# A change to a kernel

A Trainium2 kernel in raw Bass. Each change is traced through the code before it is run; then its result is given, and at the end why.

## The inputs

From the reference program:

~~~python
kernel_name = 'mk_decoder_postln_d1_seqx_r4_e5bc86'
~~~

The reference program's inputs, by name, type and shape:

~~~text
x: float32 [4, 512, 512]
ctx_1024: float32 [4, 512, 256]
L0_attn_wq: float32 [512, 2048]
L0_attn_wk: float32 [512, 2048]
L0_attn_wv: float32 [512, 2048]
L0_attn_conv_q_w: float32 [2048, 4]
L0_attn_conv_k_w: float32 [2048, 4]
L0_attn_conv_v_w: float32 [2048, 4]
L0_attn_A_log: float32 [16]
L0_attn_dt_bias: float32 [2048]
L0_attn_proxy_w: float32 [128, 128]
L0_attn_unc_w: float32 [512, 64]
L0_attn_head_embed: float32 [16, 4]
L0_attn_mlp_w1: float32 [8, 32]
L0_attn_mlp_b1: float32 [32]
L0_attn_mlp_w2: float32 [32, 32]
L0_attn_mlp_b2: float32 [32]
L0_attn_bb_w: float32 [32]
L0_attn_bb_b: float32 [1]
L0_attn_bd_w: float32 [32]
L0_attn_bd_b: float32 [1]
L0_attn_lam_w: float32 [32]
L0_attn_lam_b: float32 [1]
L0_attn_ab_w: float32 [32]
L0_attn_ab_b: float32 [1]
L0_attn_ad_w: float32 [32]
L0_attn_ad_b: float32 [1]
L0_attn_g1_w: float32 [512, 128]
L0_attn_g2_w: float32 [128, 2048]
L0_attn_g2_b: float32 [2048]
L0_attn_onorm_w: float32 [128]
L0_attn_wo: float32 [2048, 512]
L0_xattn_in_proj_w: float32 [512, 256]
L0_xattn_conv_w: float32 [512, 4]
L0_xattn_conv_b: float32 [512]
L0_xattn_x_proj_w: float32 [48, 512]
L0_xattn_dt_proj_w: float32 [512, 16]
L0_xattn_dt_proj_b: float32 [512]
L0_xattn_A_log: float32 [512, 16]
L0_xattn_D: float32 [512]
L0_ffn_Wg: float32 [1408, 512]
L0_ffn_Wu: float32 [1408, 512]
L0_ffn_Wd: float32 [512, 1408]
L0_ffn_Wr: float32 [8, 512]
L0_ffn_Ag: float32 [8, 16, 512]
L0_ffn_Bg: float32 [8, 1408, 16]
L0_ffn_Au: float32 [8, 16, 512]
L0_ffn_Bu: float32 [8, 1408, 16]
L0_ffn_Ad: float32 [8, 16, 1408]
L0_ffn_Bd: float32 [8, 512, 16]
~~~

## The kernel

This version passes the check below. Parts that the changes do not touch are left out, as marked.

~~~python
import math
from contextlib import ExitStack
import concourse.bass as bass
from concourse import mybir
F32 = mybir.dt.float32
I32 = mybir.dt.int32
ALU = mybir.AluOpType
ACT = mybir.ActivationFunctionType
AX_X = mybir.AxisListType.X
P = 128
B, T, D = 4, 512, 512
DC = D // P
TT = T // P
H = 16
BINS = 64
HID = 32
EPS = 1e-6
NORM_EPS = 1e-5
LEVELS = 7
DI, DS, DR, CTX = 512, 16, 16, 256
# ... lines 21 to 28 left out
P_K, P_V, P_Q = 0, 1, 2
SLOW, FAST = 0, 1
NEG_K, QUERY = 0, 1
PAIRS = 2 * TT
C_G2B, C_BIAS1, C_DECAY = 12, 13, 14
UNITS = H * B
FINE = 5
BW = 32
HB = BW // 2
# ... lines 38 to 41 left out
S_K, S_V, S_VH, S_ERR = range(4)
# ... lines 43 to 47 left out
def compact(ap, h):
    return ap.rearrange("p x (s h) -> p x s h", h=h)
def sums_of(level, rates=slice(0, 2)):
# ... lines 51 to 57 left out
    def has(self, ahead):
        return 0 <= self.n + ahead < UNITS
    def due(self, ahead, per, count):
        return per * (self.n + ahead) + count
    def head_due(self, ahead, per, count):
        return per * ((self.n + ahead) // B) + count
    def head(self, ahead):
        return (self.n + ahead) // B
    def batch(self, ahead):
        return (self.n + ahead) % B
    def ring(self, ahead, size):
        return (self.n + ahead) % size
def need(engine, semaphore, value):
    if value > 0:
        engine.wait_ge(semaphore, value)
# ... lines 73 to 75 left out
def attn_stage(nc, io):
    with ExitStack() as ctx:
        def sb(name, shape, dt=F32):
            return ctx.enter_context(nc.sbuf_tensor("a_" + name, shape, dt))
        spent = io.setdefault("spent", [])
        def sem(name):
            spent.append(ctx.enter_context(nc.semaphore("a_" + name)))
            return spent[-1]
        pb = ctx.enter_context(nc.psum_tensor("a_pb", [P, 8, 512], F32))
        sum_w = sb("sum_w", [P, P + SUMS])
# ... lines 86 to 94 stand in the diff
        x_t = io["shared"]
        g_t = sb("g_t", [P, B * T])
        head_cols = sb("head_cols", [P, H + 1, 15])
        w1_diag = sb("w1_diag", [TT * 4, P])
# ... lines 99 to 105 left out
        taps = sb("taps", [P, 3, 4])
# ... lines 107 to 109 left out
        acc = sb("acc", [P, 3, T])
# ... lines 111 to 114 left out
        junk = sb("junk", [P, 2, TT, P])
        gram = sb("gram", [P, TT, 2, BW])
        dots = sb("dots", [P, TT, 2])
        vvh = sb("vvh", [P, TT])
# ... lines 119 to 124 stand in the diff
        feats_t = sb("feats_t", [TT * 4, P])
# ... lines 126 to 138 left out
        nq = sb("nq", [P, 2, 2, 2, T])
        ks = sb("ks", [P, 2, 2, T])
        apt_fine = sb("apt_fine", [P, PAIRS, 2, BW])
        apt = sb("apt", [P, 2, PAIRS, P])
# ... lines 143 to 151 left out
        state = sb("state", [P, 2, P])
# ... lines 153 to 169 stand in the diff
        r_psum = pb[:, RU, 0:2 * P].rearrange("p (r t) -> p r t", r=2)
# ... lines 171 to 173 left out
        o_psum = r_psum[:, SLOW]
# ... lines 175 to 178 left out
        x_psum = pb[:, INV, PAIRS * HB:2 * PAIRS * HB].rearrange("p (i t) -> p i t", i=PAIRS)
# ... lines 180 to 192 left out
        def fine_psum(level):
            return pb[:, level % 2, 0:2 * PAIRS * HB].rearrange("p (i k t) -> p i k t", i=PAIRS, k=2)
        def lo_hi(pair):
            lo = slice(2 * BW * pair, 2 * BW * pair + BW)
            return lo, slice(lo.stop, lo.stop + BW)
        def block_of(g):
# ... lines 199 to 205 stand in the diff
            sem("v_turned"), sem("v_kept"), sem("vhat"), sem("v_squared"), sem("vh_squared"))
        err_ready, vvh_ready, err_squared = sem("err_ready"), sem("vvh_ready"), sem("err_squared")
        gram_sum, gram_kept, dots_ready = sem("gram_sum"), sem("gram_kept"), sem("dots_ready")
# ... lines 209 to 223 left out
        kt_sum, kt_ready, r_sum, r0_ready, r_ready = (
# ... lines 225 to 232 stand in the diff
        const_in, zeroed, soft, bias_sum, bias_kept = (
# ... lines 234 to 254 left out
        with nc.Block() as block:
            @block.sync
            def _(sp):
# ... lines 258 to 260 left out
                def slot(s):
# ... lines 262 to 295 left out
                        rows_of(R_QUERY, 48)
# ... lines 297 to 304 stand in the diff
                            sp.dma_start(g2[:], io["g2"][s.head(-3) + 1]).then_inc(g2_in, 16)
                    if s.has(3) and s.batch(3) == B - 1 and s.n + 3 < UNITS - 1:
                        for i, landed in ((P_K, wk_in), (P_V, wv_in)):
                            hold(projected, s.due(3, 3, i + 1))
                            sp.dma_start(w_qkv[:, i], io["w_qkv"][s.head(3) + 1][:, i]).then_inc(landed, 16)
                sp.dma_start(w_qkv[:, P_K], io["w_qkv"][0][:, P_K]).then_inc(wk_in, 16)
# ... lines 311 to 313 left out
                for dst, src in ((small[:], "small"), (sum_w[:], "sum_w"), (proxy[:], "proxy"), (eye[:], "eye"),
# ... lines 315 to 317 left out
                    sp.dma_start(dst, io[src]).then_inc(const_in, 16)
                sp.dma_start(w_qkv[:, P_Q], io["w_qkv"][0][:, P_Q]).then_inc(wq_in, 16)
# ... lines 320 to 322 left out
                over_units(slot)
# ... lines 324 to 330 stand in the diff
            @block.tensor
            def _(pe):
                def project(s, ahead, i, k):
                    b = s.batch(ahead)
# ... lines 335 to 440 left out
                def recur_odd(s, c):
                    m2, chunk = s.ring(-1, 2), slice(c * P, (c + 1) * P)
                    pe.wait_ge(u_ready, s.due(-1, TT, c + 1))
                    if c == 0:
                        pe.wait_ge(apt_spread, s.due(-1, 1, 1))
# ... lines 446 to 456 stand in the diff
                        pe.wait_ge(kt_ready, s.due(-1, TT - 1, c + 1))
                        need(pe, state_ready, s.due(-1, TT - 1, c))
                        for rate in (SLOW, FAST):
                            mm = nc.tensor.matmul(s_psum[:, rate], kt_sb[:, rate], u_sb[:, rate],
# ... lines 461 to 516 left out
                def gram_kq(s):
                    pe.wait_ge(silued, s.due(2, 3, P_Q + 1))
                    pe.wait_ge(vh_squared, s.due(2, 1, 1))
                    for t in range(TT):
                        for g in range(BLOCKS):
                            at = slice(t * P + g * BW, t * P + (g + 1) * BW)
                            mm = nc.tensor.matmul(gram_psum[block_of(g), t], kq[:, s.ring(2, 4), NEG_K, at],
# ... lines 524 to 535 stand in the diff
                    nc.tensor.matmul(rows_psum, vals[:].rearrange("p q c -> p (q c)"), sum_w[:],
                                     start=True, stop=True).then_inc(rows_sum, 1)
                def gate_logits(s):
                    pe.wait_ge(g2_in, s.head_due(-3, 16, 16))
                    if s.has(2):
                        pe.wait_ge(convolved, s.due(2, 3, P_Q + 1))
                    need(pe, gate_ready, s.due(-3, 1, 0))
                    b = s.batch(-3)
                    nc.tensor.matmul(pb[:, KQ_BANK], g2[:], g_t[:, b * T:(b + 1) * T],
# ... lines 545 to 552 stand in the diff
# ... lines 553 to 609 left out
                def slot(s):
# ... lines 611 to 629 left out
                    if late.has(0):
# ... lines 631 to 638 stand in the diff
                        project(late, 3, P_K, 0)
                    if s.n == UNITS + 1:
# ... lines 641 to 755 left out
            def _(act):
# ... lines 757 to 797 left out
                def scale_r0(s):
# ... lines 799 to 801 left out
                    for rate in (SLOW, FAST):
                        last = nc.scalar.activation(r_sb[:, rate], v_tok[:, s.ring(-1, 4), 0], ACT.Copy,
                                                    scale=beta_v[:, s.ring(-1, 4), rate, 0:1])
                    last.then_inc(r0_ready, 1)
                def copy_kt(s, c):
                    act.wait_ge(kt_sum, s.due(-1, TT - 1, c + 1))
                    need(act, s_sum, s.due(-1, TT - 1, c))
                    nc.scalar.copy(kt_sb[:], kt_psum).then_inc(kt_ready, 1)
                def hide_1(s):
                    if s.batch(1) == 0:
                        head_col(bias1, s, 1, C_BIAS1)
                    act.wait_ge(hid1_sum, s.due(1, 1, 1))
                    need(act, hid2_sum, s.due(1, 1, 0))
# ... lines 815 to 827 stand in the diff
                    nc.scalar.activation(hid2[:], hop, ACT.Silu, bias=small[:, 5:6]).then_inc(hid2_ready, 1)
                def tanh_t(s):
                    act.wait_ge(z_ready, s.due(1, 1, 1))
                    need(act, vals_ready, s.due(1, 1, 0))
                    nc.scalar.activation(t_out[:], z_out[:], ACT.Tanh, scale=0.5).then_inc(t_ready, 1)
# ... lines 833 to 878 left out
                def copy_ks(s):
                    need(act, kt_sum, s.due(-1, TT - 1, TT - 1))
                    act.wait_ge(silued, s.due(1, 3, P_K + 1))
                    odd = right(kq[:, s.ring(1, 4), NEG_K:NEG_K + 1], 1)
                    nc.scalar.copy(right(ks[:, s.ring(1, 2)], 1), spread(odd, [P, 2, T // 2, 1])).then_inc(ks_ready, 1)
                def log_err(s):
# ... lines 885 to 893 stand in the diff
                    lo, hi = lo_hi(0)
                    nc.scalar.copy(x_half[hi, :, lo], xy32_psum[hi])
# ... lines 896 to 908 left out
                def exp_e1(s):
                    act.wait_ge(rows_in, s.due(1, 48, 16))
                    need(act, nq_decayed, s.due(0, LEVELS, 1))
                    nc.scalar.activation(e1[:], rows[:, R_AMP:6], ACT.Exp, scale=decay[:]).then_inc(e1_ready, 1)
                def exp_tot(s):
                    if s.batch(1) == 0:
                        head_col(decay, s, 1, C_DECAY)
                    act.wait_ge(sums_in, s.due(1, 16, 16))
# ... lines 917 to 926 stand in the diff
                        last = nc.scalar.copy(y_inv[0:P // 2, s.ring(0, 2), pairs_of(rate), P // 2:P],
                                              y64_psum[half_of(rate)])
                    last.then_inc(y64_ready, 1)
                def copy_feats(s):
                    act.wait_ge(feats_sum, s.due(2, 1, 1))
                    need(act, hid1_sum, s.due(2, 1, 0))
                    nc.scalar.copy(feats_t[:], hop[0:TT * 4]).then_inc(feats_kept, 1)
# ... lines 934 to 976 left out
                def slot(s):
# ... lines 978 to 1002 left out
                    if s.n == UNITS + 1:
                        ssm_first(FIRST_DBL)
                    if late.has(1):
                        tanh_t(late)
                    if late.has(-1):
                        copy_kt(late, 1)
                    if late.has(2):
# ... lines 1010 to 1012 left out
                    if s.n == UNITS + 1:
                        ssm_first(FIRST_DT)
                    if late.has(-1):
                        copy_u(late, 1)
                    if late.has(-2):
                        square_o(late)
                    if late.has(1):
                        copy_rows(late)
                    if late.has(-1):
# ... lines 1022 to 1034 left out
                    if s.n == UNITS + 1:
# ... lines 1036 to 1043 stand in the diff
                        copy_32(late)
# ... lines 1045 to 1068 left out
                    if late.has(0):
# ... lines 1070 to 1077 stand in the diff
                        ssm_first(FIRST_EXP)
# ... lines 1079 to 1104 left out
                    if s.has(2):
                        tap(s, 2, P_Q)
                    if s.n == UNITS - 1:
# ... lines 1108 to 1115 stand in the diff
                nc.scalar.activation(cols[:, 10], small[:, 33:49], ACT.Abs)
                act.drain()
                nc.scalar.activation(cols[:, 10], cols[:, 10], ACT.Exp, scale=-1.0)
                act.drain()
                nc.scalar.activation(cols[:, 10], cols[:, 10], ACT.Ln, bias=1.0).then_inc(soft, 1)
# ... lines 1121 to 1123 left out
            def _(dve):
# ... lines 1125 to 1141 stand in the diff
                    dve.wait_ge(silued, s.due(1, 3, P_K + 1))
                    need(dve, kt_sum, s.due(-1, TT - 1, TT - 1))
                    even = left(kq[:, s.ring(1, 4), NEG_K:NEG_K + 1], 1)
                    nc.vector.tensor_tensor(left(ks[:, s.ring(1, 2)], 1), spread(even, [P, 2, T // 2, 1]),
                                            right(e1[:], 1), ALU.mult).then_inc(ks_decayed, 1)
                def decay_nq(s, level):
                    hs, n2 = 1 << level, s.ring(0, 2)
# ... lines 1149 to 1175 left out
                def keep(s, level):
# ... lines 1177 to 1185 left out
                    nc.vector.copy_predicated(
                        right(apt_fine[:].rearrange("p i k t -> p (i k) t"), hs),
                        spread(compact(mask_u[:, level:level + 1], hs), [P, 2 * PAIRS, HB // hs, hs]),
                        compact(src.rearrange("p i k t -> p (i k) t"), hs)).then_inc(kept, 1)
                def grow(s, level):
                    hs = 1 << level
                    dve.wait_ge(x_sum, s.due(0, FINE - 1, level))
# ... lines 1193 to 1200 stand in the diff
                    dve.wait_ge(vals_ready, s.due(0, 1, 1))
                    need(dve, apt_spread, s.due(-1, 1, 1))
                    dve.sem_inc(passed, 1)
# ... lines 1204 to 1206 left out
                def seed_y(s):
                    dve.wait_ge(y_reset, s.due(0, 1, 1))
# ... lines 1209 to 1217 stand in the diff
                    dve.wait_ge(s_sum, s.due(-1, TT - 1, c + 1))
# ... lines 1219 to 1247 left out
                def dot_vvh(s):
# ... lines 1249 to 1251 left out
                    for t in range(TT):
                        last = nc.vector.tensor_tensor_reduce(
# ... lines 1254 to 1277 stand in the diff
                    nc.vector.reciprocal(invs[:], dens[:]).then_inc(invs_ready, 1)
                def prepare_nq(s, kind):
                    free, count, landed = ((r_sum, TT - 1, 32), (o_sum, TT, 48))[kind]
                    dve.wait_ge(silued, s.due(1, 3, P_Q + 1))
                    dve.wait_ge(rows_in, s.due(1, 48, landed))
                    need(dve, free, s.due(-1, count, count))
                    part = nq[:, s.ring(1, 2), kind]
# ... lines 1285 to 1324 left out
                def slot(s):
# ... lines 1326 to 1331 left out
                        keep(late, 1)
# ... lines 1333 to 1339 stand in the diff
                    if s.n == UNITS:
# ... lines 1341 to 1348 left out
                        residual(late, 1)
# ... lines 1350 to 1355 stand in the diff
                    if late.has(2):
# ... lines 1357 to 1372 left out
                        gate_o(late)
# ... lines 1374 to 1379 stand in the diff
                    if late.has(0):
                        keep(late, 4)
# ... lines 1382 to 1394 stand in the diff
                        ssm_first(2)
                    if late.has(1):
# ... lines 1397 to 1402 stand in the diff
                        first_ks(late)
                    if late.has(1):
                        prepare_nq(late, QUERY)
# ... lines 1406 to 1412 stand in the diff
                        ssm_first(3)
                    if s.n == UNITS - 1:
# ... lines 1415 to 1426 left out
                for i in range(3):
                    nc.vector.tensor_copy(taps[:, i], head_cols[:, 0, 4 * i:4 * i + 4]).then_inc(taps_ready, 1)
                for src, dst in ((small[:, 6:11], cols[:, 5, 0:5]), (small[:, 11:16], b_out[:])):
                    for o, base, delta, op in ((0, 0, 1, ALU.subtract), (1, 0, 1, ALU.add),
# ... lines 1431 to 1437 stand in the diff
                dve.wait_ge(zeroed, 1)
                nc.vector.tensor_scalar(head_cols[:, 0:H, C_G2B], head_cols[:, 0:H, C_G2B], 0.5, None, ALU.mult)
# ... lines 1440 to 1445 left out
            def _(pool):
# ... lines 1447 to 1473 left out
                def norms_dens(s):
# ... lines 1475 to 1491 left out
                    nc.gpsimd.tensor_scalar(dens[:, 2], dens[:, 2], EPS, None, ALU.add).then_inc(dens_ready, 1)
                    b = s.batch(2)
                    pool.wait_ge(ent_ready, 1 if s.n == -2 else 2)
# ... lines 1495 to 1500 stand in the diff
                    need(pool, o_sum, s.due(-2, TT, TT))
                    pool.sem_inc(passed, 1)
# ... lines 1503 to 1531 left out
                def reset_y(s):
                    if s.has(0):
                        pool.drain()
                        pool.wait_ge(xy32_sum, s.due(0, 1, 1))
                        pool.sem_inc(passed, 1)
                    nc.gpsimd.tensor_copy(y_fine[:], spread(eye[:].unsqueeze(1), [P, PAIRS, BW])).then_inc(y_reset, 1)
                def slot(s):
                    late = s.at(-1)
                    if late.has(1):
# ... lines 1541 to 1546 stand in the diff
# ... lines 1547 to 1549 left out
                    if late.has(1):
# ... lines 1551 to 1558 stand in the diff
                over_units(slot)
def norm_deviation(act, stats, eps_col, var_ready, dev_ready, due):
    act.wait_ge(var_ready, due)
    act.activation(stats[:, :, 6:7], stats[:, :, 7:8], ACT.Sqrt, bias=eps_col[:]).then_inc(dev_ready, 1)
# ... lines 1563 to 1575 left out
        last = dve.tensor_scalar(out[:, i], sums[:, i], stats[:, i, 8:9], stats[:, i, 6:7],
                                 ALU.subtract, ALU.mult)
    return last
def ssm_block_stage(nc, io):
    with ExitStack() as ctx:
        def sb(name, shape):
            return ctx.enter_context(nc.sbuf_tensor("m_" + name, shape, F32))
        def ps(name, shape):
            return ctx.enter_context(nc.psum_tensor("m_" + name, list(shape), F32))
        def sem(name):
            return ctx.enter_context(nc.semaphore("m_" + name))
        ROWS, LEAD = 3, 4
# ... lines 1588 to 1593 stand in the diff
# ... lines 1594 to 1596 left out
        cols = sb("cols", [P, ET, 4 + 1 + 1 + 1 + DS])
# ... lines 1598 to 1614 left out
        w_o = io["big"][:, 0:H * D].rearrange("p (h d) -> p h d", h=H)
        o_t = io["big"][:, H * D:].rearrange("p (q h t) -> p q h t", q=2, h=H)
# ... lines 1617 to 1627 left out
        MEAN, VAR, DEV, SHIFT = 8, 9, 10, 11
# ... lines 1629 to 1634 stand in the diff
        neg_a_ready = sem("neg_a_ready")
        projected = sem("projected")
        tapped = sem("tapped")
        convolved = sem("convolved")
# ... lines 1639 to 1698 left out
        with nc.Block() as block:
# ... lines 1700 to 1705 stand in the diff
                sp.dma_start(ident[:], io["ident"]).then_inc(weights, 16)
# ... lines 1707 to 1763 left out
            def _(pe):
# ... lines 1765 to 1794 left out
                def project(b, tt, head):
# ... lines 1796 to 1802 stand in the diff
                    mm = nc.tensor.matmul(p_o[:], o_t[:, q % 2, head], w_o[:, head], start=(head == 0), stop=(head == H - 1),
                                          skip_group_check=True)
                    if head == H - 1:
# ... lines 1806 to 1884 left out
            def _(act):
# ... lines 1886 to 1963 left out
                def decay(j):
# ... lines 1965 to 1969 left out
                    if row >= 2 and et == 0:
# ... lines 1971 to 1982 stand in the diff
# ... lines 1983 to 2181 left out
def mlp_stage(nc, io):
    with ExitStack() as ctx:
        def sb(name, shape, dt=F32):
            return ctx.enter_context(nc.sbuf_tensor("f_" + name, shape, dt))
        def sem(name):
            return ctx.enter_context(nc.semaphore("f_" + name))
        pb = ctx.enter_context(nc.psum_tensor("f_pb", [P, 8, 512], F32))
        ident, w_r, before = io["ident_sb"], io["w_r_sb"], io["before_sb"]
        eps_col = sb("eps_col", [P, 1])
# ... lines 2191 to 2205 left out
        gate = sb("gate", [P, 3, T])
# ... lines 2207 to 2256 left out
        stored = sem("stored")
# ... lines 2258 to 2480 left out
def layouts(inputs, np):
    a = {k.replace("L0_", ""): np.asarray(v) for k, v in inputs.items()}
    def pack(x):
        return np.ascontiguousarray(x)
# ... lines 2485 to 2487 left out
        return pack(np.kron(np.eye(TT, dtype=np.float32), x))
    ident = np.eye(P, dtype=np.float32)
# ... lines 2490 to 2504 left out
    out["w1_embed"] = pack(np.tile(a["attn_mlp_w1"][4:8], (1, B)))
    out["embed_t"] = pack(a["attn_head_embed"].T)
    out["small"] = pack(np.concatenate([
        np.tile(a["attn_mlp_w1"][0:4].T, (B, 1)),
        np.tile(np.stack([a["attn_mlp_b1"], a["attn_mlp_b2"]], 1), (B, 1)),
        np.tile(np.stack([a["attn_" + n + "_w"] for n in ("bb", "bd", "lam", "ab", "ad")], 1), (B, 1)),
        np.tile(np.stack([a["attn_" + n + "_b"] for n in ("bb", "bd", "lam", "ab", "ad")], 1), (P, 1)),
        a["attn_onorm_w"][:, None],
        np.tile(a["attn_A_log"][None, :], (P, 1)),
        a["attn_dt_bias"].reshape(H, P).T], axis=1))
    taps = [a["attn_conv_" + n + "_w"].reshape(H, P, 4) for n in "kvq"]
    out["head_cols"] = pack(np.concatenate(taps + [a["attn_g2_b"].reshape(H, P, 1)], axis=2).transpose(1, 0, 2))
    heads = np.stack([a["attn_w" + n].reshape(DC, P, H, P).transpose(2, 1, 0, 3) for n in "kvq"], axis=2)
    out["w_qkv"] = pack(np.concatenate([heads, np.zeros_like(heads[:1])]))
    out["g2"] = pack(a["attn_g2_w"].reshape(P, H, P).transpose(1, 0, 2))
# ... lines 2520 to 2526 left out
    for level in range(FINE):
# ... lines 2528 to 2546 left out
    out["before"] = pack(np.tile(np.tril(np.ones((E, E), np.float32), -1)[None], (P, 1, 1)))
# ... lines 2548 to 2554 left out
    io = {n: nc.dram_tensor("in_" + n, a.shape, mybir.dt.from_np(a.dtype), kind="ExternalInput").ap()
          for n, a in arrays.items()}
# ... lines 2557 to 2559 left out
        io[name] = nc.dram_tensor(name, shape, F32, kind="Internal").ap()
# ... lines 2561 to 2574 left out
~~~

## The check

Each version is built for the chip and then run in the instruction-level simulator with its race detector on. The run must end, and the outputs must be finite and agree with the reference within bounds. A version can fail by a data race, a semaphore race, a deadlock, NaN or inf, wrong values, a read of memory that it has not written, or a refusal by the build. The simulator fills memory that was never written with NaN and refuses most reads of bytes that still belong to an earlier tile. The race detector takes semaphore waits and drains, with what follows from them, as order. Queue order serves between TensorE's matmuls and transposes, except in the row-tile case below; on another engine it does not order a compute instruction's write after an earlier compute instruction's read, whatever the distance. It also counts as data races, when nothing orders them, two engines on one PSUM bank and 32-partition quadrant, reads included; two matmuls from different row tiles of one tiling mode into one bank and quadrant; and two Pool instructions in which different Q7 cores both read or both write the same 16 partitions, the cores being counted from each operand's start partition. A wait on an engine's compute instruction covers its earlier compute instructions. Most reads of SBUF or PSUM bytes last written under another tensor's name are refused, padding included.

## Change 1, to the kernel above

~~~diff
--- before.py
+++ after.py
@@ -86,9 +86,6 @@
         ident = sum_w[:, 0:P]
         eye = sb("eye", [P, BW])
         eye_i = sb("eye_i", [P, BW], I32)
-        mean_w = sb("mean_w", [P, P])
-        eps_col = sb("eps_col", [P, 1])
-        onorm_half = sb("onorm_half", [P, 1])
         mask_u = sb("mask_u", [P, FINE, HB], I32)
         mask_l = sb("mask_l", [P, FINE, HB], I32)
         small = sb("small", [P, 49])
@@ -119,6 +116,7 @@
         squares = sb("squares", [P, 4, TT])
         norms = sb("norms", [P, 4, TT])
         halves = sb("halves", [P, 4, TT])
+        minus_halves = sb("minus_halves", [P, TT])
         dens = sb("dens", [P, 3, TT])
         invs = sb("invs", [P, 3, TT])
         feats = sb("feats", [P, TT, 4])
@@ -153,17 +151,17 @@
         r_sb = sb("r_sb", [P, 2, P])
         u_sb = sb("u_sb", [P, 2, P])
         kt_sb = sb("kt_sb", [P, 2, P])
-        o_t = sb("o_t", [P, 4, T])
-        o_sq = sb("o_sq", [P, T])
-        logs_o = sb("logs_o", [P, T])
-        rroot_rows = sb("rroot_rows", [P, T])
+        o_tok = sb("o_tok", [P, 4, TT, P])
+        o_even = sb("o_even", [P, TT, P])
+        o_out = sb("o_out", [P, 2, T])
+        o_squares = sb("o_squares", [P, 3, TT])
         lgs = nq[:].rearrange("p n k r t -> p (n k r t)")[:, 0:3 * B * TT * BINS].rearrange("p (q i n) -> p q i n", q=3, n=BINS)
-        g1 = o_sq[:].rearrange("p (k c) -> p k c", k=DC)
-        unc = logs_o[:, 0:DC * BINS].rearrange("p (k n) -> p k n", k=DC)
-        w1_embed = logs_o[0:4, DC * BINS:DC * BINS + P]
-        embed_t = logs_o[0:4, DC * BINS + P:DC * BINS + P + H]
-        cols = rroot_rows[:, 0:12 * B * TT].rearrange("p (q i) -> p q i", q=12)
-        chunk_rows = rroot_rows[:, 12 * B * TT:12 * B * TT + TT]
+        g1 = o_even[:]
+        unc = o_out[:, 0, 0:DC * BINS].rearrange("p (k n) -> p k n", k=DC)
+        w1_embed = o_out[0:4, 0, DC * BINS:DC * BINS + P]
+        embed_t = o_out[0:4, 0, DC * BINS + P:DC * BINS + P + H]
+        cols = o_out[:, 1, 0:12 * B * TT].rearrange("p (q i) -> p q i", q=12)
+        chunk_rows = o_out[:, 1, 12 * B * TT:12 * B * TT + TT]
         gate = sb("gate", [P, T])
         KQ_BANK, V_BANK, INV, RU, KT_S, HOP = 2, 3, 4, 5, 6, 7
         v_psum = pb[:, V_BANK].rearrange("p (c t) -> p c t", c=TT)
@@ -199,7 +197,7 @@
             return slice(g * BW, (g + 1) * BW)
         wk_in, wv_in, wq_in, g2_in = sem("wk_in"), sem("wv_in"), sem("wq_in"), sem("g2_in")
         rows_out, rows_in, sums_in = sem("rows_out"), sem("rows_in"), sem("sums_in")
-        o_stored = (sem("o_stored0"), sem("o_stored1"), sem("o_stored2"), sem("o_stored3"))
+        o_stored = (sem("o_stored0"), sem("o_stored1"))
         projected = sem("projected")
         taps_ready, tapped, convolved, silued = sem("taps_ready"), sem("tapped"), sem("convolved"), sem("silued")
         v_turned, v_kept, vhat, v_squared, vh_squared = (
@@ -225,8 +223,9 @@
             sem("kt_sum"), sem("kt_ready"), sem("r_sum"), sem("r0_ready"), sem("r_ready"))
         u_sum, u_ready, o_sum, o_kept, s_sum, state_ready = (
             sem("u_sum"), sem("u_ready"), sem("o_sum"), sem("o_kept"), sem("s_sum"), sem("state_ready"))
-        o_squared, mean_sum, mean_logged, rroot_ready = (
-            sem("o_squared"), sem("mean_sum"), sem("mean_logged"), sem("rroot_ready"))
+        o_squared, rroot_ready, o_scaled, o_turned = (
+            sem("o_squared"), sem("rroot_ready"), sem("o_scaled"), sem("o_turned"))
+        tap_added, grown = sem("tap_added"), sem("grown")
         gate_sum, gate_ready, o_ready = sem("gate_sum"), sem("gate_ready"), sem("o_ready")
         cleared, passed = sem("cleared"), sem("passed")
         x_in = [sem(f"x_in{b}") for b in range(B)]
@@ -297,8 +296,8 @@
                     if s.has(-3):
                         hold(o_ready, s.due(-3, 1, 1))
                         b = s.batch(-3)
-                        sp.dma_start(io["attn_o"][s.head(-3)][:, b * T:(b + 1) * T], o_t[:, s.ring(-3, 4)]
-                                     ).then_inc(o_stored[s.ring(-3, 4)], 16)
+                        sp.dma_start(io["attn_o"][s.head(-3)][:, b * T:(b + 1) * T], o_out[:, s.ring(-3, 2)]
+                                     ).then_inc(o_stored[s.ring(-3, 2)], 16)
                         if b == B - 1 and s.n - 3 < UNITS - 1:
                             hold(gate_sum, s.due(-3, 1, 1))
                             hold(g2_in, s.head_due(-3, 16, 16))
@@ -324,7 +323,7 @@
                 sp.wait_ge(first_dbl_ready, 1)
                 sp.dma_start(io["ssm_bc"][0], first_dbl[DR:]).then_inc(first_dbl_stored, 16)
                 for stored in o_stored:
-                    sp.wait_ge(stored, 16 * UNITS // 4)
+                    sp.wait_ge(stored, 16 * UNITS // 2)
                 for landed in (wk_in, wv_in, wq_in):
                     sp.wait_ge(landed, 16 * H)
                 sp.wait_ge(first_dbl_stored, 16)
@@ -446,11 +445,11 @@
                         pe.wait_ge(kept_32, s.due(-1, 1, 1))
                         pe.wait_ge(kept_64, s.due(-1, 1, 1))
                     for rate in (SLOW, FAST):
-                        mm = nc.tensor.matmul(o_psum, u_sb[:, rate], apt[:, m2, rate * TT + c],
+                        mm = nc.tensor.matmul(o_psum, apt[:, m2, rate * TT + c], u_sb[:, rate],
                                               start=(rate == SLOW), stop=(rate == FAST and c == 0))
                     if c:
                         for rate in (SLOW, FAST):
-                            mm = nc.tensor.matmul(o_psum, state[:, rate], nq[:, m2, QUERY, rate, chunk],
+                            mm = nc.tensor.matmul(o_psum, nq[:, m2, QUERY, rate, chunk], state[:, rate],
                                                   start=False, stop=(rate == FAST))
                     mm.then_inc(o_sum, 1)
                     if c < TT - 1:
@@ -524,12 +523,14 @@
                                                   kq[:, s.ring(2, 4), :, at], start=True, stop=True,
                                                   tile_position=(0, g * BW))
                     mm.then_inc(gram_sum, 1)
-                def mean_square(s):
-                    pe.wait_ge(o_squared, s.due(-2, 1, 1))
+                def turn_o(s):
+                    pe.wait_ge(o_scaled, s.due(-3, 1, 1))
                     if s.has(1):
                         pe.wait_ge(z_ready, s.due(1, 1, 1))
                         pe.wait_ge(rows_kept, s.due(1, 1, 1))
-                    nc.tensor.matmul(pb[:, HOP], mean_w[:], o_sq[:], start=True, stop=True).then_inc(mean_sum, 1)
+                    for t in range(TT):
+                        mm = nc.tensor.transpose(pb[:, HOP, t * P:(t + 1) * P], o_even[:, t], ident)
+                    mm.then_inc(o_turned, 1)
                 def turn_rows(s):
                     pe.wait_ge(vals_ready, s.due(1, 1, 1))
                     need(pe, dots_ready, s.due(1, 1, 1))
@@ -545,8 +546,8 @@
                                      start=True, stop=True).then_inc(gate_sum, 1)
                 def turn_feats(s):
                     pe.wait_ge(feats_ready, s.due(2, 1, 1))
-                    if s.has(-2):
-                        pe.wait_ge(mean_logged, s.due(-2, 1, 1))
+                    if s.has(-3):
+                        pe.wait_ge(o_ready, s.due(-3, 1, 1))
                     nc.tensor.matmul(hop[0:TT * 4], feats[:].rearrange("p c f -> p (c f)"), ident,
                                      start=True, stop=True).then_inc(feats_sum, 1)
                 def hidden_1(s):
@@ -631,8 +632,8 @@
                         w_fine_sum(late, 2)
                     if late.has(-1):
                         recur_odd(late, 1)
-                    if late.has(-2):
-                        mean_square(late)
+                    if late.has(-3):
+                        turn_o(late)
                     if late.has(0):
                         products(late, 4)
                     if late.has(3):
@@ -815,13 +816,21 @@
                     nc.scalar.activation(hid1[:], hop, ACT.Silu, bias=bias1[:]).then_inc(hid1_ready, 1)
                 def square_o(s):
                     act.wait_ge(o_kept, s.due(-2, TT, TT))
-                    need(act, mean_sum, s.due(-2, 1, 0))
-                    nc.scalar.activation(o_sq[:], o_t[:, s.ring(-2, 4)], ACT.Square).then_inc(o_squared, 1)
+                    need(act, rroot_ready, s.due(-2, 1, 0))
+                    for t in range(TT):
+                        last = nc.scalar.activation(junk[:, 0, t], o_tok[:, s.ring(-2, 4), t], ACT.Square,
+                                                    accum_out=o_squares[:, 0, t:t + 1])
+                    last.then_inc(o_squared, 1)
+                def scale_o(s):
+                    act.wait_ge(rroot_ready, s.due(-3, 1, 1))
+                    need(act, o_turned, s.due(-3, 1, 0))
+                    for t in range(TT):
+                        last = nc.scalar.activation(o_even[:, t], o_tok[:, s.ring(-3, 4), t], ACT.Copy,
+                                                    scale=o_squares[:, 2, t:t + 1])
+                    last.then_inc(o_scaled, 1)
                 def copy_o(s, c):
                     act.wait_ge(o_sum, s.due(-1, TT, c + 1))
-                    if c == 0 and s.has(-5):
-                        act.wait_ge(o_stored[s.ring(-1, 4)], stored_due(s))
-                    nc.scalar.copy(o_t[:, s.ring(-1, 4), c * P:(c + 1) * P], o_psum).then_inc(o_kept, 1)
+                    nc.scalar.copy(o_tok[:, s.ring(-1, 4), c], o_psum).then_inc(o_kept, 1)
                 def hide_2(s):
                     act.wait_ge(hid2_sum, s.due(1, 1, 1))
                     need(act, out_sum, s.due(1, 1, 0))
@@ -885,9 +894,6 @@
                     act.wait_ge(normed, s.due(2, 1, 1))
                     need(act, feats_sum, s.due(2, 1, 0))
                     nc.scalar.activation(feats[:, :, 3], norms[:, S_ERR], ACT.Ln, bias=1.0).then_inc(l1p_ready, 1)
-                def log_mean(s):
-                    act.wait_ge(mean_sum, s.due(-2, 1, 1))
-                    nc.scalar.activation(logs_o[:], pb[:, HOP], ACT.Ln, bias=eps_col[:]).then_inc(mean_logged, 1)
                 def copy_xy32(s):
                     act.wait_ge(xy32_sum, s.due(0, 1, 1))
                     need(act, w_sum, s.due(-1, 6, 6))
@@ -917,10 +923,6 @@
                     need(act, state_ready, s.due(-1, TT - 1, TT - 1))
                     nc.scalar.activation(tot[:, s.ring(1, 2)], amp_sums[:], ACT.Exp,
                                          scale=decay[:]).then_inc(tot_ready, 1)
-                def root_rows(s):
-                    act.drain()
-                    need(act, o_ready, s.due(-2, 1, 0))
-                    nc.scalar.activation(rroot_rows[:], logs_o[:], ACT.Exp, scale=-0.5).then_inc(rroot_ready, 1)
                 def copy_y64(s):
                     act.wait_ge(y64_sum, s.due(0, 1, 1))
                     for rate in (SLOW, FAST):
@@ -1036,8 +1038,8 @@
                         ssm_first(FIRST_DT + 1)
                     if late.has(-1):
                         copy_u(late, 2)
-                    if late.has(-2):
-                        log_mean(late)
+                    if late.has(-3):
+                        scale_o(late)
                     if late.has(-1):
                         copy_o(late, 2)
                     if late.has(0):
@@ -1070,8 +1072,6 @@
                         copy_64(late)
                     if s.has(-1):
                         scale_r0(s)
-                    if late.has(-2):
-                        root_rows(late)
                     if s.n == UNITS + 2:
                         ssm_first(FIRST_LN)
                     if s.n == UNITS + 1:
@@ -1108,8 +1108,6 @@
                         ssm_first(1)
                     if s.has(1):
                         hide_1(s)
-                def stored_due(s):
-                    return 16 * ((s.n - 5) // 4 + 1)
                 act.wait_ge(const_in, 16 * CONSTANTS)
                 nc.scalar.activation(cols[:, 8], small[:, 17:33], ACT.Exp)
                 nc.scalar.activation(cols[:, 9], small[:, 33:49], ACT.Relu)
@@ -1125,17 +1123,17 @@
                 def load_taps(s, ahead, i):
                     nc.vector.tensor_copy(taps[:, i].unsqueeze(1), head_cols[:, bass.ds(s.head(ahead) + 1, 1), 4 * i:4 * i + 4]
                                           ).then_inc(taps_ready, 1)
-                def convolve(s, ahead, i):
-                    dve.wait_ge(tapped, s.due(ahead, 3, i + 1))
+                def convolve(s, ahead, i, d):
+                    if d == 1:
+                        dve.wait_ge(tapped, s.due(ahead, 3, i + 1))
+                    else:
+                        dve.wait_ge(tap_added, s.due(ahead, 6, 2 * i + d - 1))
                     src = pb[:, V_BANK if i == P_V else KQ_BANK]
-                    for d in range(1, 4):
-                        last = nc.vector.scalar_tensor_tensor(acc[:, i, d:T], src[:, 0:T - d], taps[:, i, 3 - d:4 - d],
-                                                              acc[:, i, d:T], ALU.mult, ALU.add)
-                        if d < 3:
-                            dve.drain()
-                    last.then_inc(convolved, 1)
-                    if s.batch(ahead) == B - 1:
-                        dve.drain()
+                    last = nc.vector.scalar_tensor_tensor(acc[:, i, d:T], src[:, 0:T - d], taps[:, i, 3 - d:4 - d],
+                                                          acc[:, i, d:T], ALU.mult, ALU.add)
+                    last.then_inc(convolved if d == 3 else tap_added, 1)
+                    if d == 3 and s.batch(ahead) == B - 1:
+                        dve.wait_ge(convolved, s.due(ahead, 3, i + 1))
                         load_taps(s, ahead, i)
                 def first_ks(s):
                     dve.wait_ge(e1_ready, s.due(1, 1, 1))
@@ -1193,8 +1191,9 @@
                     dve.sem_inc(passed, 1)
                     nc.vector.copy_predicated(
                         left(x_fine[:], hs), spread(compact(mask_l[:, level:level + 1], hs), [P, PAIRS, HB // hs, hs]),
-                        compact(x_psum, hs))
-                    dve.drain()
+                        compact(x_psum, hs)).then_inc(grown, 1)
+                def turn_x(s, level):
+                    dve.wait_ge(grown, s.due(0, FINE, level + 1))
                     nc.vector.transpose(y_fine[:].rearrange("p i t -> p (i t)"),
                                         x_fine[:].rearrange("p i t -> p (i t)")).then_inc(xy_ready, 1)
                 def set_diag(s):
@@ -1209,9 +1208,9 @@
                     dve.sem_inc(passed, 1)
                     nc.vector.copy_predicated(
                         right(y_fine[:], 1), spread(compact(mask_u[:, 0:1], 1), [P, PAIRS, HB, 1]),
-                        compact(fine_psum(0)[:, :, NEG_K], 1))
+                        compact(fine_psum(0)[:, :, NEG_K], 1)).then_inc(grown, 1)
                 def turn_x0(s):
-                    dve.drain()
+                    dve.wait_ge(grown, s.due(0, FINE, 1))
                     nc.vector.transpose(x_fine[:].rearrange("p i t -> p (i t)"),
                                         y_fine[:].rearrange("p i t -> p (i t)")).then_inc(xy_ready, 1)
                 def new_state(s, c):
@@ -1254,24 +1253,26 @@
                             junk[:, 1, t], v_tok[:, s.ring(2, 4), t], v_psum[:, t], 1.0, 0.0, ALU.mult, ALU.add,
                             vvh[:, t:t + 1])
                     last.then_inc(vvh_ready, 1)
-                def gram_dots(s):
+                def gram_pick(s):
                     dve.wait_ge(gram_sum, s.due(2, 1, 1))
+                    need(dve, dots_ready, s.due(2, 1, 0))
                     nc.vector.tensor_tensor(
                         gram[:].rearrange("p c k t -> p (c k) t"), gram_psum.rearrange("p c k t -> p (c k) t"),
                         spread(eye[:].unsqueeze(1), [P, 2 * TT, BW]), ALU.mult).then_inc(gram_kept, 1)
-                    dve.drain()
+                def gram_dots(s):
+                    dve.wait_ge(gram_kept, s.due(2, 1, 1))
                     need(dve, normed, s.due(2, 1, 0))
                     need(dve, vals_ready, s.due(2, 1, 0))
                     nc.vector.tensor_reduce(dots[:].rearrange("p c k -> p (c k)"),
                                             gram[:].rearrange("p c k t -> p (c k) t"), AX_X, ALU.add
                                             ).then_inc(dots_ready, 1)
                 def gate_o(s):
-                    dve.wait_ge(rroot_ready, s.due(-3, 1, 1))
-                    o = o_t[:, s.ring(-3, 4)]
-                    nc.vector.scalar_tensor_tensor(o, o, onorm_half[:], rroot_rows[:], ALU.mult, ALU.mult)
-                    dve.drain()
+                    dve.wait_ge(o_turned, s.due(-3, 1, 1))
                     dve.wait_ge(gate_ready, s.due(-3, 1, 1))
-                    nc.vector.scalar_tensor_tensor(o, gate[:], 1.0, o, ALU.add, ALU.mult).then_inc(o_ready, 1)
+                    if s.has(-5):
+                        dve.wait_ge(o_stored[s.ring(-3, 2)], 16 * ((s.n - 3) // 2))
+                    nc.vector.scalar_tensor_tensor(o_out[:, s.ring(-3, 2)], gate[:], 1.0, pb[:, HOP],
+                                                   ALU.add, ALU.mult).then_inc(o_ready, 1)
                 def invert(s):
                     dve.wait_ge(dens_ready, s.due(2, 1, 1))
                     need(dve, vals_ready, s.due(2, 1, 0))
@@ -1333,7 +1334,11 @@
                     if late.has(0):
                         decay_nq(late, 1)
                     if late.has(2):
-                        convolve(late, 2, P_Q)
+                        convolve(late, 2, P_Q, 1)
+                    if late.has(2):
+                        convolve(late, 2, P_Q, 2)
+                    if late.has(2):
+                        convolve(late, 2, P_Q, 3)
                     if s.n == -1:
                         lower(1)
                         sum_widths(1)
@@ -1350,6 +1355,8 @@
                     if late.has(0):
                         grow(late, 1)
                     if late.has(0):
+                        turn_x(late, 1)
+                    if late.has(0):
                         keep(late, 2)
                     if late.has(0):
                         decay_nq(late, 3)
@@ -1374,6 +1381,8 @@
                     if late.has(0):
                         grow(late, 2)
                     if late.has(0):
+                        turn_x(late, 2)
+                    if late.has(0):
                         decay_nq(late, 5)
                     if late.has(-1):
                         new_state(late, 2)
@@ -1382,13 +1391,21 @@
                     if late.has(-1):
                         residual(late, 3)
                     if late.has(2):
+                        gram_pick(late)
+                    if late.has(2):
                         gram_dots(late)
                     if late.has(0):
                         grow(late, 3)
+                    if late.has(0):
+                        turn_x(late, 3)
                     if s.has(0):
                         set_diag(s)
                     if late.has(3):
-                        convolve(late, 3, P_K)
+                        convolve(late, 3, P_K, 1)
+                    if late.has(3):
+                        convolve(late, 3, P_K, 2)
+                    if late.has(3):
+                        convolve(late, 3, P_K, 3)
                     if s.n == -1:
                         lower(2)
                     if s.n == UNITS:
@@ -1397,6 +1414,8 @@
                         prepare_nq(late, NEG_K)
                     if late.has(0):
                         grow(late, 4)
+                    if late.has(0):
+                        turn_x(late, 4)
                     if late.has(0):
                         decay_nq(late, 6)
                     if late.has(1):
@@ -1406,7 +1425,11 @@
                     if late.has(2):
                         invert(late)
                     if s.has(2):
-                        convolve(s, 2, P_V)
+                        convolve(s, 2, P_V, 1)
+                    if s.has(2):
+                        convolve(s, 2, P_V, 2)
+                    if s.has(2):
+                        convolve(s, 2, P_V, 3)
                     if s.n == -1:
                         sum_widths(2)
                     if s.n == UNITS:
@@ -1431,7 +1454,6 @@
                                                (3, 3, 4, ALU.subtract), (4, 3, 4, ALU.add)):
                         nc.vector.tensor_tensor(dst[:, o:o + 1], src[:, base:base + 1], src[:, delta:delta + 1], op)
                     nc.vector.tensor_copy(dst[:, 2:3], src[:, 2:3])
-                nc.vector.tensor_scalar(onorm_half[:], small[:, 16:17], 0.5, None, ALU.mult)
                 dve.drain()
                 nc.vector.tensor_tensor(wo_diag[:], spread(cols[:, 5, 0:5].unsqueeze(2), [P, 5, TT]),
                                         spread(chunk_rows.unsqueeze(1), [P, 5, TT]), ALU.mult)
@@ -1495,6 +1517,15 @@
                     need(pool, feats_sum, s.due(2, 1, 0))
                     pool.sem_inc(passed, 1)
                     nc.gpsimd.tensor_copy(feats[:, :, 0], ent[:, b * TT:(b + 1) * TT])
+                def root_o(s):
+                    pool.drain()
+                    pool.wait_ge(o_squared, s.due(-2, 1, 1))
+                    need(pool, o_scaled, s.due(-2, 1, 0))
+                    pool.sem_inc(passed, 1)
+                    nc.gpsimd.tensor_scalar(o_squares[:, 1], o_squares[:, 0], 1.0 / P, NORM_EPS, ALU.mult, ALU.add)
+                    pool.drain()
+                    nc.gpsimd.tensor_tensor(o_squares[:, 2], o_squares[:, 1], minus_halves[:], ALU.pow)
+                    pool.drain().then_inc(rroot_ready, 1)
                 def spread_apt(s):
                     pool.wait_ge(kept, s.due(0, FINE, FINE))
                     pool.wait_ge(diag_set, s.due(0, 1, 1))
@@ -1541,6 +1572,8 @@
                         gates_vals(late)
                     if late.has(0):
                         spread_apt(late)
+                    if late.has(-2):
+                        root_o(late)
                     if late.has(2):
                         norms_dens(late)
                     if late.has(0):
@@ -1551,8 +1584,7 @@
                         reset_y(late)
                 nc.gpsimd.memset(head_cols[:, H], 0.0)
                 nc.gpsimd.memset(head_cols[:, 0:H, 13:15], 0.0)
-                nc.gpsimd.memset(mean_w[:], 1.0 / P)
-                nc.gpsimd.memset(eps_col[:], NORM_EPS)
+                nc.gpsimd.memset(minus_halves[:], -0.5)
                 pool.drain().then_inc(zeroed, 1)
                 pool.wait_ge(const_in, 16 * CONSTANTS)
                 pool.wait_ge(cleared, 1)
@@ -1588,6 +1620,7 @@
         N = ET * DS
         ident, w_r, before = io["ident_sb"], io["w_r_sb"], io["before_sb"]
         eps_col = sb("eps_col", [P, 1])
+        onorm = sb("onorm", [P, 2])
         ctx_t = io["soon"][:, 0:4 * T].rearrange("p (q k t) -> p q k t", q=2, k=2)
         w_in = io["soon"][:, 4 * T:].rearrange("p (k d) -> p k d", k=2)
         x2_t_0 = io["soon"][:, 0:4 * T].rearrange("p (k t) -> p k t", k=DC)
@@ -1629,6 +1662,9 @@
         weights = sem("weights")
         cols_in = sem("cols_in")
         o_weights = sem("o_weights")
+        w_o_ready = sem("w_o_ready")
+        onorm_in = sem("onorm_in")
+        half_ready = sem("half_ready")
         ctx_in = [sem(f"ctx_in{i}") for i in range(2)]
         o_in = [sem(f"o_in{i}") for i in range(2)]
         x_in = sem("x_in")
@@ -1700,6 +1736,7 @@
             @block.sync
             def _(sp):
                 sp.dma_start(cols[:], io["ssm_cols"]).then_inc(cols_in, 16)
+                sp.dma_start(onorm[:, 0:1], io["small"][:, 16:17]).then_inc(onorm_in, 16)
                 for q in range(ROWS):
                     sp.dma_start(b_rows[:, q], spread(io["ssm_bc"][0, q:q + 1], [P, T])).then_inc(b_in[q], 16)
                     sp.dma_start(c_rows[:, q], spread(io["ssm_bc"][0, DS + q:DS + q + 1], [P, T])).then_inc(c_in[q], 16)
@@ -1796,7 +1833,7 @@
                     q = b * TT + tt
                     if head == 0:
                         if q == 0:
-                            pe.wait_ge(o_weights, 16)
+                            pe.wait_ge(w_o_ready, 4)
                         pe.wait_ge(o_in[q % 2], 16 * (q // 2 + 1))
                         if q:
                             pe.wait_ge(o_added, q)
@@ -1971,12 +2008,22 @@
                         act.wait_ge(scanned, row - 1)
                     nc.scalar.activation(da[:, row % 2, et, 1:T], delta[:, b % 2, et, 1:T], ACT.Exp,
                                          scale=neg_a[:, et, n:n + 1]).then_inc(da_ready, 1)
+                def scale_w_o(part):
+                    if part == 0:
+                        act.wait_ge(onorm_in, 16)
+                        nc.scalar.activation(onorm[:, 1:2], onorm[:, 0:1], ACT.Copy, scale=0.5).then_inc(half_ready, 1)
+                        act.wait_ge(half_ready, 1)
+                        act.wait_ge(o_weights, 16)
+                    heads = slice(part * H // 4, (part + 1) * H // 4)
+                    nc.scalar.activation(w_o[:, heads], w_o[:, heads], ACT.Copy, scale=onorm[:, 1:2]).then_inc(w_o_ready, 1)
                 for j in range(LEAD):
                     decay(j)
                 for b in range(B):
                     for i in range(N):
                         if b * N + i + LEAD < B * N:
                             decay(b * N + i + LEAD)
+                        if b == 0 and 4 <= i < 12 and i % 2 == 0:
+                            scale_w_o((i - 4) // 2)
                         step = ahead(b, i, ACT_STEPS)
                         if step is not None:
                             prepare(b + 1, step)
~~~

### Trace

1. Hunks in order.
- Constants and tiles: `mean_w`, `eps_col`, `onorm_half` go; `minus_halves` [P,TT] comes in.
- `o_t`, `o_sq`, `logs_o`, `rroot_rows` become `o_tok` [P,4,TT,P], `o_even` [P,TT,P], `o_out` [P,2,T], `o_squares` [P,3,TT]; the aliases `g1`, `unc`, `w1_embed`, `embed_t`, `cols`, `chunk_rows` move.
- Semaphores: `o_stored` goes from 4 to 2; `mean_sum` and `mean_logged` go; `o_scaled`, `o_turned`, `tap_added`, `grown` are new.
- SP: the store reads `o_out[:, ring 2]`; the final count is `16*UNITS//2`.
- PE: `recur_odd` swaps its operands for `o_psum` (bank RU); `mean_square` becomes `turn_o` into HOP (unit -3); `turn_feats` waits `o_ready`.
- ACT: `square_o` accumulates into `o_squares[:,0]`; `scale_o` is new; `copy_o` loses its store wait; `log_mean` and `root_rows` go, and `scale_o` takes the slot place of `log_mean`.
- DVE: `convolve` is split by d; `grow`/`turn_x` and `gram_pick`/`gram_dots` are split; `gate_o` reads HOP.
- Pool: `root_o`, `minus_halves`.
- SSM stage: `onorm`, `w_o_ready`, `scale_w_o`.

2. Aliases. `unc`, `w1_embed` and `embed_t` use `o_out[:,0]`: 4*64+128+16 = 400 columns, under 512. `cols` and `chunk_rows` use `o_out[:,1]`: 12*16+4 = 196. Setup overlap with the first `gate_o` (unit 0) is remote. The new tiles take 8192+2048+4096 bytes plus small ones, the old ones 8192+3*2048. Three [P,T]-sized tiles leave and three such sizes come; `mean_w` leaves too. In the attention stage space does not grow.

3. `recur_odd` operands. Before, `matmul(o_psum, u_sb, apt)` gave u.T @ apt, [channel, token]. Now apt.T @ u gives [token, channel]. The state term `nq[..., chunk]` against `state` contracts the key partition and gives [token, channel] as well. Shapes are all 128x128, with `start` only on SLOW. The values agree.

4. Normalisation. `square_o` sums squares over channels per token; `root_o` computes (sum/128 + 1e-5)^-0.5, and `scale_o` uses it as a per-partition scale. `turn_o` transposes to [channel, token]. The factor 0.5*onorm, formerly in `gate_o`, moves into `w_o`, whose partition is the channel. `small[:, 16:17]` is that column. `scale_w_o` runs at i = 4, 6, 8, 10, giving parts 0..3 and `w_o_ready` 4, which the PE waits for. Algebra preserved.

5. `o_tok` reuse: does `copy_o` of unit n-1 overwrite slot (n-1)%4 while unit n-5 is being read? `copy_o` waits `o_sum`, issued by the PE after the `turn_o` of unit n-5, which waited `o_scaled`. Closed through that chain.

6. `o_squares`: `square_o` of unit n-2 needs `rroot_ready` >= n-2, so unit n-3 has been read. `root_o` needs `o_scaled` >= n-2 before rewriting index 2. Balanced.

7. `o_out`: for unit m = n-3, `gate_o` waits 16*(m//2) on `o_stored[m%2]`; at m=2 that is 16, at m=3 it is 16 on the other. The last per-parity count is 16*32 = 512, matching `16*UNITS//2`. Right.

8. `convolve` counts: `tap_added` gets two per part. For unit u, part i, d=2 waits 6u+2i+1 and d=3 waits 6u+2i+2, if parts complete in the order K, V, Q per unit. Slot order on DVE: Q for late+2 (unit n+1), K for late+3 (n+2), V for s+2 (n+2). Per unit the order is K, V, then Q in the next slot. The counts fit. `grown`: level 0 gives 1, `grow` levels 1..4 give 2..5, and `turn_x` waits level+1. These fit FINE=5.

9. The handoff among ACT, PE and DVE now has a new direction. In the old code the PE's `mean_square(late)` waited `o_squared`, which ACT produced right after `copy_u(late, 1)`; `log_mean`, a consumer of the PE, sat after `copy_u(late, 2)`. Now the PE's `turn_o(late)` stands where `mean_square` was and runs `pe.wait_ge(o_scaled, s.due(-3, 1, 1))`, while its producer `scale_o(late)` stands where `log_mean` was, after `copy_u(late, 2)`. Can `copy_u(late, 2)` finish before `turn_o` lets the PE go on?

10. Take late.n = 3: `late.has(-1)` and `late.has(-3)` both hold. PE order: `recur_odd(late, 1)`, then directly `turn_o(late)` with `o_scaled` >= 1, then `products(late, 4)`. The printed `recur_odd` with c=1 waits `u_ready`, does the o product, then the `s_psum` product of chunk 1. Chunk 2's u comes from its residual, which needs the state after chunk 1. DVE makes that state only after `dve.wait_ge(s_sum, s.due(-1, TT - 1, c + 1))`. So the r and u products of chunk 2 must be issued on the PE after the s product of `recur_odd(late, 1)`.

11. The body of `copy_u` and the tail of `recur_odd` are left out. For an escape, that tail would have to hold chunk 2's r product, its residual round trip and the u product. The separate slot calls `residual(late, c)`, `copy_u(late, c)` and `recur_odd(late, c)`, and the separate `r_sum`, `u_sum` and `o_sum`, speak for a later PE step. Then ACT at `copy_u(late, 2)` waits for a `u_sum` which the PE issues after `turn_o`, and the PE at `turn_o` waits for an `o_scaled` that ACT issues after `copy_u(late, 2)`. The Trainium skill (architecture page) states that each engine has its own instruction stream and synchronises only by semaphores, so neither stream can step over its wait.

12. Can an earlier slot satisfy it? `scale_o` is called once per slot with `late.has(-3)`, and late.n=3 is its first call. `o_scaled` is 0 then and `turn_o` wants 1. No other line increments it. The PE and ACT stay blocked; DVE follows at the latest at `gate_o`, which waits `o_turned`.

13. HOP reuse: while units flow, `turn_feats` waits `o_ready`. In the tail it is absent, and `turn_o` of unit 63 could write HOP while `gate_o` of unit 62 reads it, unless the left-out gate activation stands before `scale_o`. This is open but comes much later.

14. `minus_halves` is written by Pool itself and drained before `zeroed`. `root_o` uses SBUF only, with drains between its steps. `gate_o` has one PSUM input, which is legal. `gram` rewriting waits `dots_ready`. Sound.

15. Weighing: the wait cycle at late.n = 3 would be met on every schedule, far ahead of the possible tail race on HOP. The only reservation is the left-out placement of chunk 2's u product. The forecast is a deadlock.

Verdict before the run: it deadlocks (chance of passing: 13 in 100).

### Result

The version was refused by the build.

~~~text
ValueError: Your last dimension for in_small ap.ap=[[49, 128]] isn't contiguous! This results in O(n) DMAs for 1 element each. Fix or silence with `dma_start(..., allow_slow_non_contiguous=True)` or `with nc.allow_non_contiguous_dma(reason=...)`, which add [1, 1] padding
  line 2617, in kernel: ssm_block_stage(nc, io)
  line 1736, in ssm_block_stage: @block.sync
  line 1739, in _: sp.dma_start(onorm[:, 0:1], io["small"][:, 16:17]).then_inc(onorm_in, 16)
~~~

## Trying a fix

The message names the source `in_small`, pattern [[49, 128]], at the new load `io["small"][:, 16:17]`. Its rows hold 49 floats, so one column is 128 single elements 49 apart; the unit dimension is dropped and the step left is 49, not 1. No trace step noted this; the attention stage loads `small` whole. A repair must read contiguous runs: whole rows into `onorm`, then column 16, as that proven load does; a silencing flag would only hide the fault. No other printed load takes one column. The refusal also left steps 9 to 12 untested: `turn_o` waits for `scale_o`, likely placed behind chunk 2's u. `scale_o` therefore moves beside `square_o`, where `o_squared` served the PE before. Step 13's open overwrite of HOP gets a wait for `o_ready`.

~~~diff
--- before.py
+++ after.py
@@ -526,4 +526,5 @@
                 def turn_o(s):
                     pe.wait_ge(o_scaled, s.due(-3, 1, 1))
+                    need(pe, o_ready, s.due(-3, 1, 0))
                     if s.has(1):
                         pe.wait_ge(z_ready, s.due(1, 1, 1))
@@ -1019,4 +1020,6 @@
                     if late.has(-2):
                         square_o(late)
+                    if late.has(-3):
+                        scale_o(late)
                     if late.has(1):
                         copy_rows(late)
@@ -1039,6 +1042,4 @@
                     if late.has(-1):
                         copy_u(late, 2)
-                    if late.has(-3):
-                        scale_o(late)
                     if late.has(-1):
                         copy_o(late, 2)
@@ -1621,5 +1622,5 @@
         ident, w_r, before = io["ident_sb"], io["w_r_sb"], io["before_sb"]
         eps_col = sb("eps_col", [P, 1])
-        onorm = sb("onorm", [P, 2])
+        onorm = sb("onorm", [P, 50])
         ctx_t = io["soon"][:, 0:4 * T].rearrange("p (q k t) -> p q k t", q=2, k=2)
         w_in = io["soon"][:, 4 * T:].rearrange("p (k d) -> p k d", k=2)
@@ -1737,5 +1738,5 @@
             def _(sp):
                 sp.dma_start(cols[:], io["ssm_cols"]).then_inc(cols_in, 16)
-                sp.dma_start(onorm[:, 0:1], io["small"][:, 16:17]).then_inc(onorm_in, 16)
+                sp.dma_start(onorm[:, 0:49], io["small"]).then_inc(onorm_in, 16)
                 for q in range(ROWS):
                     sp.dma_start(b_rows[:, q], spread(io["ssm_bc"][0, q:q + 1], [P, T])).then_inc(b_in[q], 16)
@@ -2012,9 +2013,9 @@
                     if part == 0:
                         act.wait_ge(onorm_in, 16)
-                        nc.scalar.activation(onorm[:, 1:2], onorm[:, 0:1], ACT.Copy, scale=0.5).then_inc(half_ready, 1)
+                        nc.scalar.activation(onorm[:, 49:50], onorm[:, 16:17], ACT.Copy, scale=0.5).then_inc(half_ready, 1)
                         act.wait_ge(half_ready, 1)
                         act.wait_ge(o_weights, 16)
                     heads = slice(part * H // 4, (part + 1) * H // 4)
-                    nc.scalar.activation(w_o[:, heads], w_o[:, heads], ACT.Copy, scale=onorm[:, 1:2]).then_inc(w_o_ready, 1)
+                    nc.scalar.activation(w_o[:, heads], w_o[:, heads], ACT.Copy, scale=onorm[:, 49:50]).then_inc(w_o_ready, 1)
                 for j in range(LEAD):
                     decay(j)
~~~

Whole rows of 49 pass the contiguity check, and `scale_o` now needs only `rroot_ready` and `o_turned` from the slot before, so `turn_o` is fed before chunk 2. The wait for `o_ready` asks only for the previous unit's gate. The tile grows by 192 bytes per partition, likely affordable. Left-out slot order around `gate_o`, and the SSM stage's wait for four `w_o_ready` counts, could still hide a fault. Passing is somewhat likelier than not. Chance of passing: 60 in 100.

The patched version failed with a data race.

~~~text
RaceCondition: Single-core race (core 0)
WRITE(a_junk) without proper synchronization with prior op WRITE(a_junk) which is Activation instruction #190, but this WRITE is only synchronized with Activation instructions through #189.
Prior Instruction I-47661 : ACT Activation wait:S[a_normed]>=4 out=[dt.float32@a_junk_set:[[1024, 128], [1, 128]], dt.float32@a_squares_set+4:[[16, 128], [1, 1]]] in=[dt.float32@a_v_tok_set:[[2048, 128], [1, 128]], 0, 1, 0] func=ActivationFunctionType.Square 
Current Instruction I-47670 : ACT Activation wait:S[a_o_kept]>=4 out=[dt.float32@a_junk_set:[[1024, 128], [1, 128]], dt.float32@a_o_squares_set:[[12, 128], [1, 1]]] in=[dt.float32@a_o_tok_set:[[2048, 128], [1, 128]], 0, 1, 0] func=ActivationFunctionType.Square 
~~~

### A second try, on top of the first

The load's refusal is gone and the build passes; a second fault that it hid now shows. The message names two ACT writes of `junk`: I-47661, a Square of `v_tok` with sum into `squares`, and I-47670, `square_o` with sum into `o_squares`. The second has waited for `a_o_kept` at 4, the four chunks of unit 0, and is ordered only through Activation instruction #189; the first is #190. Change 1 set this off by sending the squares, once in `o_sq`, to `junk[:, 0, t]`. A wait in `square_o` could still leave later `junk` writers in left-out lines unordered, so the output gets a place of its own. `o_out` of the same unit serves: `gate_o` writes it later, behind `o_squared`, `rroot_ready`, `o_scaled` and `o_turned`. Only the store of the unit two earlier must be awaited.

~~~diff
--- before.py
+++ after.py
@@ -819,6 +819,8 @@
                     act.wait_ge(o_kept, s.due(-2, TT, TT))
                     need(act, rroot_ready, s.due(-2, 1, 0))
+                    if s.has(-4):
+                        act.wait_ge(o_stored[s.ring(-2, 2)], 16 * ((s.n - 2) // 2))
                     for t in range(TT):
-                        last = nc.scalar.activation(junk[:, 0, t], o_tok[:, s.ring(-2, 4), t], ACT.Square,
+                        last = nc.scalar.activation(o_out[:, s.ring(-2, 2), t * P:(t + 1) * P], o_tok[:, s.ring(-2, 4), t], ACT.Square,
                                                     accum_out=o_squares[:, 0, t:t + 1])
                     last.then_inc(o_squared, 1)
~~~

The squares leave `junk`, so none of their writes meets the `v_tok` squares there. For unit 2 the wait asks 16, the store of unit 0, and so on by parity; that store follows the previous unit's chain, so no cycle is seen. Setup data under `o_out` were likewise overwritten by ACT at unit 0 in the old kernel. No space is added. Races in the tail on HOP or in the SSM scaling remain possible, so the odds are modest. Chance of passing: 62 in 100.

The patched version passed the check.

The run confirms that the patched version builds and that no race was reported with the squares in `o_out`; it was not run on a chip. The first patch cures the load fault, at 192 bytes per partition, and the second the `junk` race. The first try's "must read contiguous runs" was too strict: the message names the number of one-element DMAs, not wrong values, and offers a permission as another remedy. No printed line reads `junk`, so the race report alone shows no wrong output. `square_o` now waits for the `attn_o` store of the unit two earlier. The move of `scale_o` rests on left-out lines, and neither it nor the HOP wait was tested alone, so no deadlock or HOP race is proven.

## Why change 1 failed

In a raw Bass kernel like this one the builder refuses a DRAM access pattern whose last dimension isn't contiguous, as with the step of 49 here, unless the call or a context around it permits it; that rule comes from the message. The Trainium skill (DMA page) says such a last dimension becomes one descriptor per element. Before the change, VectorE read the column in SBUF. The second fault's rule: off TensorE, two writes of the same bytes need a wait or a drain between them, even on ACT's own queue; formerly `o_sq` kept them apart.

On a chip. The build refuses this version, so no program exists and nothing reaches a chip.

The trace in hindsight. Step 4 checked that "`small[:, 16:17]` is that column" and stopped at the value: a correct column is not yet an accepted DMA source. Step 14 checked operands but passed over the new `dma_start`. The printed `sb("small", [P, 49])` and the concatenation in `layouts` give the row pitch, which shows the refusal to anyone who knows the builder's rule.

Steps 4 and 6 followed the sums of `square_o` into `o_squares`, but no step asked who else writes its other output, `junk[:, 0, t]`. The left-out lines hide the other writer; the shared name was the hint.

Step 15 called a deadlock "met on every schedule". The refusal comes before any semaphore is waited on. The cycle of steps 9 to 12 is likely but was not run: the first try moved `scale_o` before a simulation took place. The late HOP reuse of step 13 was likewise given a wait before it was run, so the pass settles neither question.

To carry over. When a change to a raw Bass kernel adds a DMA that takes one column or another strided slice of a DRAM array, write out the source's [step, count] pairs after dropping size-1 dimensions; if the last dimension isn't contiguous and neither the call nor a context around it gives permission, expect the builder to refuse it. When it sends an output to a shared scratch tile, look for a wait or a drain that orders it with the other uses of the same bytes.
